# A change to a kernel

A Trainium2 kernel in raw Bass. Each change is traced through the code before it is run; then its result is given, and at the end why.

## The inputs

From the reference program:

~~~python
kernel_name = 'mk_prb_d2_jaxref_r8_d135a6'
~~~

The reference program's inputs, by name, type and shape:

~~~text
L0_attn_x: float32 [4, 512, 128]
L0_attn_Wq: float32 [128, 128]
L0_attn_Wk: float32 [128, 128]
L0_attn_Wv: float32 [128, 128]
L0_attn_Wu: float32 [128, 128]
L0_attn_rel_bias: float32 [511, 8]
L0_ffn_w_gate: float32 [352, 128]
L0_ffn_w_up: float32 [352, 128]
L0_ffn_w_down: float32 [128, 352]
L1_attn_w_cq: float32 [128, 96]
L1_attn_g_qnorm: float32 [96]
L1_attn_w_dq_nope: float32 [96, 512]
L1_attn_w_dq_rope: float32 [96, 1024]
L1_attn_w_ckv: float32 [128, 32]
L1_attn_g_kvnorm: float32 [32]
L1_attn_w_dk_nope: float32 [32, 512]
L1_attn_w_dv: float32 [32, 512]
L1_attn_w_krope: float32 [128, 64]
L1_attn_w_imp: float32 [128, 1]
L1_attn_w_selk: float32 [128, 1536]
L1_attn_w_selv: float32 [128, 512]
L1_attn_w_wink: float32 [128, 1536]
L1_attn_w_winv: float32 [128, 512]
L1_attn_w_gate: float32 [128, 3]
L1_attn_w_proj: float32 [512, 128]
L1_ffn_kernel_router_DE: float32 [128, 8]
L1_ffn_kernel_gating_EDF: float32 [8, 128, 256]
L1_ffn_kernel_up_EDF: float32 [8, 128, 256]
L1_ffn_kernel_down_EFD: float32 [8, 256, 128]
~~~

## The kernel

This version passes the check below. Parts that the changes do not touch are left out, as marked.

~~~python
from contextlib import ExitStack
import concourse.bass as bass
from concourse import mybir
ALU = mybir.AluOpType
ACT = mybir.ActivationFunctionType
F32 = mybir.dt.float32
BF16 = mybir.dt.bfloat16
I32 = mybir.dt.int32
AX_X = mybir.AxisListType.X
P = 128
B, S, D = 4, 512, 128
TT = S // P
# ... lines 13 to 19 left out
QB = 16
PIECES = [(0, [(0, 0, 512)]), (1, [(1, 0, 384), (3, 384, 128)]), (2, [(2, 0, 256)])]
H1, NOPE, ROPE, VH = 16, 32, 64, 32
QK = NOPE + ROPE
QL, KVL, KEEP = 96, 32, 32
SCALE = float(QK) ** -0.5
# ... lines 26 to 33 stand in the diff
MAGIC = 1.5 * 2.0 ** 22
EXP_BITS = 0x7F800000
C_ID, C_UT, C_CM, C_HM, C_LT8, C_IO, C_BM, C_END = 0, 128, 256, 384, 392, 456, 488, 616
class Steps:
    def __init__(self, eng, sem, base):
        self.eng, self.sem, self.base, self.n = eng, sem, base, 0
    def link(self, ins):
        self.n += 1
# ... lines 42 to 63 stand in the diff
    def __init__(self, kinds):
        self.kinds, self.offset, at = kinds, {}, 0
        for part, times in PARTS:
            self.offset[part] = at
# ... lines 68 to 71 left out
    def at(self, b, part, g, k=0):
        n = b * self.batch + self.offset[part] + self.upto(part, k)
        return n + (g - 1) * self.upto(part, None) if part == "middle" else n
ALL_KINDS = ACT_READS | DVE_READS
def program(nc, t):
    with ExitStack() as ctx:
        def sb(name, shape, dt=F32):
            return ctx.enter_context(nc.sbuf_tensor(name, shape, dt))
        def sem(name):
            return ctx.enter_context(nc.semaphore(name))
        bank = [ctx.enter_context(nc.psum_tensor(f"bank{i}", [P, 512], F32)) for i in range(8)]
# ... lines 83 to 95 left out
        ident = cst[:, C_ID:C_ID + P]
# ... lines 97 to 101 left out
        rope = sb("rope", [P, 4, TT, ROPE])
# ... lines 103 to 106 left out
        w0 = sb("w0", [P, 4, D])
# ... lines 108 to 117 left out
        wwin = sb("wwin", [P, H1, QK + VH])
        wproj = sb("wproj", [P, NG, D])
        wexp = [sb(f"wexp{j}", [P, 3, 2 * P]) for j in range(2)]
        xs = sb("xs", [P, TT, D])
# ... lines 122 to 127 stand in the diff
        mv = sb("mv", [P, TT, 2])
        pause = sb("pause", [P, 1])
        rs = [sb(f"rs{i}", [P, TT, 2]) for i in range(5)]
        QN = TT * FF
# ... lines 132 to 134 left out
        hq = sb("hq", [P, QN])
# ... lines 136 to 146 left out
        sbias = carve(0, [P, 3, 512])
        wt0_ = carve(0, [P, 6, 512])
# ... lines 149 to 155 stand in the diff
        gtmp = sb("gtmp", [P, 8])
        scol = sb("scol", [P, TT])
# ... lines 158 to 165 left out
        k_tok = carve(1, [P, TT, GH, QK])
# ... lines 167 to 186 left out
        probT = sb("probT", [P, 4, 512])
        sums = sb("sums", [P, 2, TT, GH])
# ... lines 189 to 195 stand in the diff
        top = sb("top", [P, TT, 8])
        rk = sb("rk", [P, TT, E, E])
        rk2 = sb("rk2", [P, TT, E, E])
        rank8 = sb("rank8", [P, TT, E])
# ... lines 200 to 204 left out
        names = """w_in cst_in x_in ext_in ext_out bias_in out_done ew_in0 ew_in1 ed_in0 ed_in1
            pool_init dve_setup act_setup pe_setup bias_ok bias_masked wq_ready
            ln_var ln_std xn_ready xq_ready tr_ready xnT_ready proj_ready proj_read k0m_ready v0_ready
            gu_ready sg_done h_part hq_ready s0_ready s0_biased w0_done av0_done hqT_tr hqT_ready
            down_done x1_ready cat_ready srow_ready ss_ready rms_var rms_std vs_ready cn_ready kr_ready cT_tr cT_ready
            mean_ready gl_ready gmax_ready gexp_ready lg_ready pexp_ready wdif_ready wexp_ready issel_ready rank_ready
# ... lines 211 to 217 stand in the diff
        FIRST = 4
        STARTED = """exp_done misc_act misc_dve pt_ready pt_done av_done rope_add x1_part dn_ready""".split()
        misc_all, misc_a, misc_d, ropes = (Tally(k) for k in (ALL_KINDS, ACT_READS, DVE_READS, ROPES))
# ... lines 221 to 223 left out
        def _(sp):
            sp.dma_start(cst[:, :], t["consts"]).then_inc(s["cst_in"], 16)
            sp.dma_start(bias_ext[:, 0:RB], t["rel_bias_T"]).then_inc(s["ext_in"], 16)
            sp.dma_start(rope[:, :, :, :], t["rope_table"]).then_inc(s["cst_in"], 16)
# ... lines 228 to 232 left out
            sp.dma_start(hq[:, 768:768 + FF], t["L0_ffn_w_down"]).then_inc(s["cst_in"], 16)
# ... lines 234 to 249 left out
            for dst, src in loads:
                sp.dma_start(dst, src).then_inc(s["w_in"], 16)
# ... lines 252 to 254 left out
            sp.dma_start(ext_dram, bc(rows.rearrange("h (a n) -> h a n", a=1), [H0, P, EXT])).then_inc(s["ext_out"], 16)
# ... lines 256 to 258 left out
            with sp.Fori(0, B) as b:
                with sp.Fori(0, E // 2) as e2:
                    for j in range(2):
                        n = b * E + e2 * 2 + j
                        src = lambda w: t[w][bass.ds(e2 * 2 + j, 1)]
# ... lines 264 to 273 left out
        def _(pool):
# ... lines 275 to 289 left out
            def rope_rows(rows, table, tt, n, b, part, g):
                k = rows.shape[0]
                half = ROPE // 2
                tab = lambda f, lo, hi: bc(rope[0:k, table + f, tt:tt + 1, lo:hi], [k, GH, hi - lo])
# ... lines 294 to 300 left out
            def mix(b, part, g):
                it = b * NG + (NG if part == "end" else g)
                k = [x[1:] for x in STEPS[part]].index(("REP", 1))
                pool.wait_ge(s["misc_dve"], FIRST + misc_d.at(b, part, g, k + 1))
                pool.tensor_tensor(og[:, 0], og[:, 0], og[:, 1], ALU.add).then_inc(s["pool_step"], 1)
                pool.wait_ge(s["pool_step"], it)
                pool.tensor_tensor(og[:, 0], og[:, 0], og2[:, :], ALU.add).then_inc(s["og_ready"], 1)
            def small(b, part, g):
                n = 0
                for k, (_, kind, tt) in enumerate(STEPS[part]):
# ... lines 311 to 313 left out
                    pool.wait_ge(s["misc_act"], FIRST + misc_a.at(b, part, g, k + 1))
# ... lines 315 to 331 left out
        def _(dve):
            def quantise_op(k, st, src, dst, blocks):
                n = blocks * QB
                v = lambda x: x.rearrange("p (k i) -> p k i", i=QB)
                amax, scale, inv = qs[0][:, 0:blocks], qs[1][:, 0:blocks], qs[2][:, 0:blocks]
                spread = lambda x: bc(x.rearrange("p (k a) -> p k a", a=1), [P, blocks, QB])
                y, m = qy[:, 0:n], qm[:, 0:n]
                if k == 0:
                    st.link(dve.tensor_reduce(amax, v(src), AX_X, ALU.max, apply_absolute_value=True))
                elif k == 1:
                    st.link(dve.tensor_scalar(scale, amax, 1.0 / 6.0, 1e-12, ALU.mult, ALU.max))
                    st.link(dve.reciprocal(inv, scale))
                    st.link(dve.tensor_scalar(inv, inv, 1.0 - 2.0 ** -22, None, ALU.mult))
                elif k == 2:
                    st.link(dve.tensor_tensor(v(y), v(src), spread(inv), ALU.mult))
                elif k == 3:
                    st.link(dve.tensor_scalar(m.bitcast(I32), y.bitcast(I32), EXP_BITS, None, ALU.bitwise_and))
                elif k == 4:
                    st.link(dve.tensor_scalar(m, m, 1.0, MAGIC, ALU.max, ALU.mult))
                elif k == 5:
                    st.link(dve.tensor_tensor(y, y, m, ALU.add))
                elif k == 6:
                    st.link(dve.tensor_tensor(y, y, m, ALU.subtract))
                elif k == 7:
                    return dve.tensor_tensor(v(dst), v(y), spread(scale), ALU.mult)
            def quantise(*what):
# ... lines 358 to 372 stand in the diff
                dve.tensor_copy(pause[:, :], ident[:, 0:1])
                for tt in range(TT):
# ... lines 375 to 384 stand in the diff
            dve.wait_ge(s["cst_in"], 16 * 7)
            dve.tensor_copy(ident_b[:, :], ident)
            dve.tensor_copy(mask_b[:, :], cst[:, C_CM:C_CM + P])
            dve.wait_ge(s["ext_out"], 16)
            quantise(st, hq[:, 0:1120], hq[:, 0:1120], 70).then_inc(s["wq_ready"], 1)
            dve.wait_ge(s["w_in"], 16 * W_LOADS[0])
            dve.tensor_copy(wimp_row[:, :], bc(wimp_col[:, :], [P, P])).then_inc(s["wq_ready"], 1)
            dve.wait_ge(s["bias_masked"], 1)
            dve.wait_ge(s["pool_init"], 5)
            def misc(k, b, part, g, gs):
                _, kind, arg = STEPS[part][k]
                if kind not in DVE_READS:
                    return
                ps = bank[6 + k % 2]
                dve.wait_ge(s["misc_ready"], misc_all.at(b, part, g, k + 1))
                if kind == "REP":
                    dve.wait_ge(s["av_copied"], b * NG + (NG if part == "end" else g))
                    dve.tensor_tensor(og[:, arg], ogr[:, arg], ps[:, :], ALU.mult).then_inc(s["misc_dve"], 1)
                elif kind == "S2T":
                    v = ps[:, :].rearrange("p (a n) -> p a n", n=KEEP)
                    gs.link(dve.tensor_reduce(m2[:, 0, :], v, AX_X, ALU.max))
                    xv = x2[:, :].rearrange("p (a n) -> p a n", n=KEEP)
                    dve.tensor_tensor(xv, v, bc(m2[:, 0, :].rearrange("p (a n) -> p a n", n=1), [P, 16, KEEP]),
                                      ALU.subtract).then_inc(s["misc_dve"], 1)
                elif kind == "PROJ":
                    dve.tensor_tensor(x1[:, :, :], ps[:, :].rearrange("p (t n) -> p t n", t=TT), x1[:, :, :],
                                      ALU.add).then_inc(s["misc_dve"], 1)
            def selected(b, part, g, gs):
                it = b * NG + g
                k = [x[1] for x in STEPS[part]].index("SEL")
                dve.wait_ge(s["misc_act"], FIRST + misc_a.at(b, part, g, k + 1))
                dve.tensor_tensor(vs_blk[:, :, :], sel_row[:, :, QK:], blockmask, ALU.mult).then_inc(s["vs_ready"], 1)
                dve.wait_ge(s["p2_ready"], it + 1)
# ... lines 418 to 423 left out
            def weights(it):
                dve.wait_ge(s["exp_done"], FIRST + it * NCH)
                dve.reciprocal(coef[:, :, :, :], sums[:, :, :, :]).then_inc(s["inv_ready"], 1)
            def probs_out(i, it):
                n = it * NCH + i
                dve.wait_ge(s["pt_ready"], FIRST + n + 1)
                dve.wait_ge(s["av_done"], FIRST + it * (NCH // 2) + (i - 4) // 2 + 1)
                i %= NCH
                dve.tensor_copy(probT[:, i % 4, :], bank[2 + i % 2][:, :]).then_inc(s["pt_done"], 1)
            DVE_GROUP = 4
# ... lines 434 to 473 left out
            def group(b, part, g, st=None):
                it = b * NG + g
                gs = Steps(dve, s["dve_group"], it * DVE_GROUP)
                for i in range(NCH):
                    n = it * NCH + i
                    if i == 0 and part != "first":
                        weights(it)
                    dve.wait_ge(s["s_ready"], n + 1)
                    dve.wait_ge(s["exp_done"], FIRST + n - 3)
                    for k, (_, _, c0, w) in enumerate(CHUNKS[PAIR[i][1]]):
                        ins = dve.tensor_reduce(nmax[:, i % 4, k:k + 1], bank[i % 2][:, c0:c0 + w], AX_X, ALU.max, negate=True)
                    ins.then_inc(s["max_ready"], 1)
# ... lines 486 to 495 stand in the diff
                        dve.wait_ge(s["av_done"], FIRST + it * (NCH // 2))
# ... lines 497 to 516 stand in the diff
                ins.then_inc(s["k0m_ready"], 1)
                dve.wait_ge(s["proj_read"], b * 5 + 4)
# ... lines 519 to 544 left out
                st.link(dve.tensor_tensor(x1[:, :, :], b4[3], u0[:, :, :], ALU.mult))
                st.link(dve.tensor_tensor(x1[:, :, :], x1[:, :, :], xs[:, :, :], ALU.add))
# ... lines 547 to 575 stand in the diff
                dve.wait_ge(s["gl_ready"], b + 1)
                st.link(dve.tensor_reduce(gtmp[:, 0:1], bank[3][:, 0:3], AX_X, ALU.max))
# ... lines 578 to 592 left out
                for tt in range(1, TT):
                    ins = dve.tensor_tensor(selbefore[:, tt:tt + 1], selbefore[:, tt - 1:tt], issel[:, tt - 1:tt], ALU.add)
# ... lines 595 to 600 stand in the diff
                    ins = dve.tensor_scalar(onehot[:, tt, :], iota, rank[:, tt:tt + 1], issel[:, tt:tt + 1], ALU.is_equal, ALU.mult)
                ins.then_inc(s["onehot_ready"], 1)
                dve.wait_ge(s["selT_tr"], b + 1)
                dve.tensor_copy(selT[:, :, :], bc(bank[3][:, 64:64 + KEEP].rearrange("p (a k) -> p a k", a=1), [P, GH, KEEP])).then_inc(s["pre_done"], 1)
# ... lines 605 to 608 left out
                group(b, "first", 0, st)
# ... lines 610 to 617 stand in the diff
                        dve.wait_ge(s["esg_done"], 2 * n + f + 1)
                        dve.wait_ge(s["dn_ready"], FIRST + n - 1)
                        dve.tensor_tensor(fuse[:, j, f, :], esg[:, f, :], bank[2 + f][:, :], ALU.mult).then_inc(s["fuse_ready"], 1)
                def add_expert(e, j):
                    n = b * E + e
                    dve.wait_ge(s["dn_ready"], FIRST + n + 1)
                    dve.wait_ge(s["x1_part"], FIRST + n)
                    w = (fw[:, :, e:e + 1] if isinstance(e, int) else fw[:, :, bass.ds(e, 1)])
# ... lines 626 to 639 stand in the diff
            for n in range(3):
                act.wait_ge(s["pe_setup"], n + 1)
                v = bank[n][:, 0:384]
                act.activation(wgu_T[:, n, :] if n < 2 else wd_T[:, :, :].rearrange("p c n -> p (c n)"), v, ACT.Copy).then_inc(s["act_setup"], 1)
            def misc(k, b, part, g):
                _, kind, arg = STEPS[part][k]
                if kind not in ACT_READS:
                    return
                ps = bank[6 + k % 2]
                act.wait_ge(s["misc_ready"], misc_all.at(b, part, g, k + 1))
                if kind == "T":
                    h, which = arg
                    dst = {"q": qT, "k": kT, "w": wT}[which]
                    act.activation(dst[:, h, :], ps[0:QK, :], ACT.Copy).then_inc(s["misc_act"], 1)
                elif kind == "Q":
                    act.activation(q_tok[:, arg], ps[:, 0:GH * QK].rearrange("p (h n) -> p h n", h=GH),
                                   ACT.Copy, scale=SCALE).then_inc(s["misc_act"], 1)
                elif kind == "K":
                    v = ps[:, 0:GH * 64].rearrange("p (h n) -> p h n", h=GH)
                    if part != "start":
                        act.wait_ge(s["v_copied"], b * NG + g + 1)
                    act.activation(k_tok[:, arg, :, 0:NOPE], v[:, :, 0:NOPE], ACT.Copy)
                    act.activation(v_next[:, 0, arg, :].rearrange("p (h n) -> p h n", h=GH), v[:, :, NOPE:], ACT.Copy).then_inc(s["misc_act"], 1)
                elif kind == "W":
# ... lines 664 to 669 stand in the diff
                    act.activation(ksT[:, :, :], ps[0:QK, :].rearrange("p (h k) -> p h k", h=GH)[:, :, 0:KEEP], ACT.Copy).then_inc(s["misc_act"], 1)
                elif kind == "TP2":
                    act.activation(p2T[:, :], ps[:, :], ACT.Copy).then_inc(s["misc_act"], 1)
                elif kind == "S2":
                    act.activation(s2[:, :], ps[:, :], ACT.Copy).then_inc(s["misc_act"], 1)
                elif kind == "AV2":
                    if part in ("middle", "last"):
                        act.wait_ge(s["og_ready"], b * NG + g)
                    act.activation(og2[:, :], ps[:, :], ACT.Copy).then_inc(s["misc_act"], 1)
            def sums_out(it):
                act.wait_ge(s["av_done"], FIRST + it * (NCH // 2))
# ... lines 681 to 683 left out
            def weights(it):
                act.wait_ge(s["inv_ready"], it)
                for a in range(2):
                    ins = act.activation(coef_v[:, a, :, :].rearrange("p t (h v) -> p (t h) v", v=VH),
                                         bc(coef[:, a].rearrange("p t (h a) -> p (t h) a", a=1), [P, TT * GH, VH]),
                                         ACT.Copy, scale=gate[:, 2 * a:2 * a + 1])
                ins.then_inc(s["coef_ready"], 1)
            def group(b, part, g):
                it = b * NG + g
                for i in range(NCH):
# ... lines 694 to 700 left out
                    if i == 1 and part != "first":
# ... lines 702 to 714 stand in the diff
                    for k, x in enumerate(STEPS[part]):
# ... lines 716 to 727 stand in the diff
                    act.activation(dst, src, ACT.Silu).then_inc(s["proj_read"], 1)
# ... lines 729 to 739 left out
                for c in range(3):
                    act.wait_ge(s["hqT_tr"], b * 3 + c + 1)
                    k = 128 if c < 2 else 96
# ... lines 743 to 749 stand in the diff
                    src = bank[tt // 2][:, 256 * (tt % 2):256 * (tt % 2) + CAT]
                    act.activation(square[:, tt, 0:QL], src[:, 0:QL], ACT.Square, accum_out=rs[4][:, tt, 0:1])
                    ins = act.activation(square[:, tt, QL:], src[:, QL:P], ACT.Square, accum_out=rs[4][:, tt, 1:2])
                ins.then_inc(s["ss_ready"], 1)
                act.wait_ge(s["rms_var"], b + 1)
                act.activation(rs[1][:, :, :], rs[0][:, :, :], ACT.Sqrt).then_inc(s["rms_std"], 1)
                act.wait_ge(s["cT_tr"], b + 1)
                act.activation(cT[:, :], bank[7][:, :], ACT.Copy).then_inc(s["cT_ready"], 1)
                for k in range(len(STEPS["start"])):
# ... lines 759 to 773 stand in the diff
                        act.wait_ge(s["eg_ready"], 2 * FIRST + n + 1)
                        act.wait_ge(s["fuse_ready"], 2 * FIRST + n - 1)
                        act.activation(esg[:, f, :], bank[f][:, :], ACT.Silu).then_inc(s["esg_done"], 1)
            act.wait_ge(s["x_in"], 16 * (B + 1))
        @block.tensor
        def _(pe):
            def mm(out, l, r, start=True, stop=True):
                return pe.matmul(out, l, r, start=start, stop=stop, skip_group_check=True)
# ... lines 782 to 794 left out
            def misc(k, b, part, g):
                steps = STEPS[part]
                _, kind, arg = steps[k]
                ps = bank[6 + k % 2]
                free = k if k < 2 else k - 1
                pe.wait_ge(s["misc_act"], FIRST + misc_a.at(b, part, g, free))
                pe.wait_ge(s["misc_dve"], FIRST + misc_d.at(b, part, g, free))
# ... lines 802 to 811 left out
                elif kind == "T":
                    h, which = arg
                    last = max([j for j, x in enumerate(steps[:k]) if x[1] == {"q": "Q", "k": "K", "w": "W"}[which]], default=-1)
                    pe.wait_ge(s["misc_act"], FIRST + misc_a.at(b, part, g, last + 1))
                    pe.wait_ge(s["rope_add"], FIRST + ropes.at(b, part, g, last + 1))
                    if part == "start" and which == "k":
                        pe.wait_ge(s["kr_ready"], b + 1)
# ... lines 819 to 824 stand in the diff
                elif kind == "TKS":
                    pe.wait_ge(s["misc_act"], FIRST + misc_a.at(b, part, g, k))
                    pe.wait_ge(s["rope_add"], FIRST + ropes.at(b, part, g, k))
                    for h in range(GH):
                        ins = pe.transpose(ps[0:QK, h * P:(h + 1) * P], sel_row[:, h, 0:QK], ident)
                elif kind == "S2":
                    pe.wait_ge(s["misc_act"], FIRST + misc_a.at(b, part, g, k))
                    for h in range(GH):
                        ins = mm(ps[h * KEEP:(h + 1) * KEEP, :], ksT[:, h, :], qT[:, h, :])
                elif kind == "S2T":
                    pe.wait_ge(s["misc_act"], FIRST + misc_a.at(b, part, g, k))
                    for tt in range(TT):
                        ins = pe.transpose(ps[:, tt * P:(tt + 1) * P], s2[:, tt * P:(tt + 1) * P], ident)
                elif kind == "TP2":
                    pe.wait_ge(s["p2_scaled"], b * NG + g + 1)
                    for tt in range(TT):
                        ins = pe.transpose(ps[:, tt * P:(tt + 1) * P], x2[:, tt * P:(tt + 1) * P], ident)
                elif kind == "AV2":
                    pe.wait_ge(s["misc_act"], FIRST + misc_a.at(b, part, g, k))
                    pe.wait_ge(s["vs_ready"], b * NG + g + 1)
                    ins = mm(ps[:, :], vs_blk[:, :, :].rearrange("p h v -> p (h v)"), p2T[:, :])
                elif kind == "REP":
                    pe.wait_ge(s["coef_ready"], b * NG + (NG if part == "end" else g))
                    for tt in range(TT):
                        ins = mm(ps[:, tt * P:(tt + 1) * P], coef_v[:, arg, tt, :], ident)
                elif kind == "PROJ":
                    pe.wait_ge(s["og_ready"], b * NG + (NG if part == "end" else g))
# ... lines 852 to 855 left out
            def probs_T(i, n):
                pe.wait_ge(s["exp_done"], FIRST + n)
                pe.wait_ge(s["pt_done"], FIRST + n - 2)
                for k in range(4):
                    ins = pe.transpose(bank[2 + i % 2][:, k * P:(k + 1) * P], prob[:, i % 2, k * P:(k + 1) * P], ident)
                ins.then_inc(s["pt_ready"], 1)
            def values(i, it):
                pe.wait_ge(s["pt_done"], FIRST + it * NCH + i + 2)
                i %= NCH
                for a, q, c0, w in CHUNKS[PAIR[i][1]]:
                    for k in range(w // P):
                        for j in range(2):
                            h = PAIR[i + j][0]
                            ins = mm(bank[4 + a][h * VH:(h + 1) * VH, q * P:(q + 1) * P], v_now[:, a, k, h * VH:(h + 1) * VH],
                                     probT[:, (i + j) % 4, c0 + k * P:c0 + (k + 1) * P], k == 0, k == w // P - 1)
                ins.then_inc(s["av_done"], 1)
            def group(b, part, g):
# ... lines 873 to 882 stand in the diff
                    for a, q, c0, w in CHUNKS[PAIR[i][1]]:
                        keys = (kT, wT)[a]
                        mm(bank[i % 2][:, c0:c0 + w], qT[:, h, q * P:(q + 1) * P], keys[:, h, 0:w], True, False)
# ... lines 886 to 889 left out
                    if i % 2 and (i >= 3 or part != "first"):
                        if i == 3:
                            pe.wait_ge(s["v_copied"], it + 1)
                            if part != "first":
                                pe.wait_ge(s["av_copied"], it)
                        values(i - 3, it)
# ... lines 896 to 925 stand in the diff
                        pe.wait_ge(s["h_part"], b * TT + tt - 1)
                    mm(bank[5 + tt % 2][:, 0:FF], xqT[:, tt * P:(tt + 1) * P], wgu_T[:, 0, 0:FF])
                    mm(bank[7 if tt % 2 else 2][:, 0:FF], xqT[:, tt * P:(tt + 1) * P], wgu_T[:, 1, 0:FF]).then_inc(s["gu_ready"], 1)
# ... lines 929 to 957 left out
                for tt in range(TT):
                    for c in range(3):
                        k = 128 if c < 2 else 96
                        ins = mm(bank[2][:, tt * P:(tt + 1) * P], hqT[0:k, c, tt * P:(tt + 1) * P], wd_T[0:k, c, :], c == 0, c == 2)
                ins.then_inc(s["down_done"], 1)
                pe.wait_ge(s["xn_ready"], b * 2 + 2)
# ... lines 964 to 970 stand in the diff
                mm(bank[2][:, :], wimp_row[:, :], xnT[:, :]).then_inc(s["srow_ready"], 1)
                pe.wait_ge(s["mean_ready"], b + 1)
                mm(bank[3][:, 0:3], mean_rep[:, :], wgate[:, :]).then_inc(s["gl_ready"], 1)
                pe.wait_ge(s["cn_ready"], b + 1)
                for tt in range(TT):
# ... lines 976 to 982 stand in the diff
                mm(bank[3][:, 8:8 + TT], ones[:, :], selbefore[:, :], False, True).then_inc(s["rank_ready"], 1)
                pe.wait_ge(s["onehot_ready"], b + 1)
# ... lines 985 to 996 stand in the diff
                    for f in range(2):
                        pe.wait_ge(s["fuse_ready"], 2 * FIRST + 2 * n + f - 1)
                        mm(bank[f][:, :], wexp[j][:, 0, f * P:(f + 1) * P], xnT[:, :])
                        mm(bank[2 + f][:, :], wexp[j][:, 1, f * P:(f + 1) * P], xnT[:, :]).then_inc(s["eg_ready"], 1)
                def down(e, j):
                    n = b * E + e
                    pe.wait_ge(s[f"ed_in{j}"], (n - j) * 8 + 16)
                    pe.wait_ge(s["fuse_ready"], 2 * FIRST + 2 * n + 2)
                    pe.wait_ge(s["x1_part"], FIRST + n - 1)
                    for tt in range(TT):
                        for f in range(2):
# ... lines 1008 to 1021 stand in the diff
        "L1_attn_g_kvnorm", "L1_attn_w_dk_nope", "L1_attn_w_dv", "L1_attn_w_krope", "L1_attn_w_imp", "L1_attn_w_selk",
# ... lines 1023 to 1061 left out
~~~

## The check

Each version is built for the chip and then run in the instruction-level simulator with its race detector on. The run must end, and the outputs must be finite and agree with the reference within bounds. A version can fail by a data race, a semaphore race, a deadlock, NaN or inf, wrong values, a read of memory that it has not written, or a refusal by the build. The simulator fills memory that was never written with NaN and refuses most reads of bytes that still belong to an earlier tile.

## Change 1, to the kernel above

~~~diff
--- before.py
+++ after.py
@@ -26,8 +26,8 @@
 GH = 4
 NG = H1 // GH
 CAT = QL + KVL + ROPE + 8
-CHUNKS = [[(0, 3, 0, 512)], [(1, 3, 0, 512)],
-          [(0, 2, 0, 384), (0, 0, 384, 128)], [(1, 2, 0, 384), (1, 0, 384, 128)],
+CHUNKS = [[(0, 3, 0, 512)], [(0, 2, 0, 384), (0, 0, 384, 128)],
+          [(1, 3, 0, 512)], [(1, 2, 0, 384), (1, 0, 384, 128)],
           [(0, 1, 0, 256), (1, 1, 256, 256)]]
 NCH = len(CHUNKS) * GH
 E, EF = 8, 256
@@ -42,22 +42,23 @@
         ins.then_inc(self.sem, 1)
         self.eng.wait_ge(self.sem, self.base + self.n)
 PAIR = [(2 * (i // (2 * len(CHUNKS))) + i % 2, i // 2 % len(CHUNKS)) for i in range(NCH)]
-OWN = [(0, "SEL", 0), (0, "T", (2, "q")), (1, "T", (2, "k")), (2, "T", (3, "q")), (2, "T", (2, "w")), (3, "T", (3, "k")),
-       (3, "T", (3, "w")), (4, "TKS", 0), (5, "S2", 0), (7, "S2T", 0), (10, "TP2", 0), (12, "AV2", 0)]
-AHEAD = [(5, "Q", 0), (6, "Q", 1), (7, "Q", 2), (8, "Q", 3), (9, "W", 0), (10, "W", 1), (11, "W", 2), (12, "W", 3),
-         (13, "K", 0), (13, "K", 1), (14, "K", 2), (14, "K", 3),
-         (15, "T", (0, "q")), (15, "T", (1, "q")), (16, "T", (0, "w")), (16, "T", (1, "w")), (17, "T", (0, "k")), (17, "T", (1, "k"))]
-BEFORE = [(4, "REP", 0), (6, "REP", 1), (11, "PROJ", 0)]
+OWN = [(0, "SEL", 0), (0, "T", (2, "q")), (1, "T", (2, "k")), (1, "T", (0, "w")), (2, "T", (1, "w")), (3, "T", (3, "q")),
+       (3, "T", (2, "w")), (4, "T", (3, "k")), (4, "T", (3, "w")), (5, "TKS", 0), (6, "S2", 0), (8, "S2T", 0), (11, "TP2", 0), (14, "AV2", 0)]
+AHEAD = [(7, "Q", 0), (8, "Q", 1), (9, "Q", 2), (10, "Q", 3), (11, "W", 0), (12, "W", 1), (13, "W", 2), (14, "W", 3),
+         (15, "K", 0), (15, "K", 1), (16, "K", 2), (16, "K", 3),
+         (17, "T", (0, "q")), (17, "T", (1, "q")), (18, "T", (0, "k")), (18, "T", (1, "k"))]
+BEFORE = [(5, "REP", 0), (7, "REP", 1), (12, "PROJ", 0)]
+NEXT_ROW = [(12, "XN", 0), (18, "XQ", 0)]
 STEPS = {
-    "start": ([(0, k, tt) for k in "QKW" for tt in range(TT)]
-              + [(0, "T", (h, k)) for k in "qkw" for h in range(2)]),
+    "start": ([(0, k, tt) for k in "QWK" for tt in range(TT)]
+              + [(0, "T", (h, k)) for k in "qk" for h in range(2)]),
     "first": sorted(OWN + AHEAD, key=lambda x: x[0]),
     "middle": sorted(BEFORE + OWN + AHEAD, key=lambda x: x[0]),
-    "last": sorted(BEFORE + OWN, key=lambda x: x[0]),
+    "last": sorted(BEFORE + OWN + NEXT_ROW, key=lambda x: x[0]),
     "end": [(NCH, "REP", 0), (NCH, "REP", 1), (NCH, "PROJ", 0)],
 }
 PARTS = [("start", 1), ("first", 1), ("middle", NG - 2), ("last", 1), ("end", 1)]
-ACT_READS = {"T", "Q", "K", "W", "SEL", "TKS", "TP2", "AV2", "S2"}
+ACT_READS = {"T", "Q", "K", "W", "SEL", "TKS", "TP2", "AV2", "S2", "XN", "XQ"}
 DVE_READS = {"S2T", "REP", "PROJ"}
 ROPES = {"Q", "W", "SEL"}
 class Tally:
@@ -122,6 +123,7 @@
         x1 = sb("x1", [P, TT, D])
         xn = sb("xn", [P, TT, D])
         xnT = sb("xnT", [P, S])
+        xn0T = sb("xn0T", [P, S])
         xq = sb("xq", [P, TT * D])
         xqT = sb("xqT", [P, S])
         stat = sb("stat", [P, TT, 6])
@@ -149,7 +151,7 @@
         wt0 = lambda h, j, a, z: wt0_[:, h * 3 + j, a:z]
         cn = sb("cn", [P, TT, P])
         cT = sb("cT", [P, S])
-        kr = sb("kr", [P, 3, ROPE])
+        kr = sb("kr", [P, 3, 2, ROPE])
         mean_col = sb("mean_col", [P, 2])
         mean_rep = sb("mean_rep", [P, P])
         gate = sb("gate", [P, 3])
@@ -189,7 +191,7 @@
         coef = sb("coef", [P, 2, TT, GH])
         coef_v = qy[:, 0:2 * TT * P].rearrange("p (a t n) -> p a t n", a=2, t=TT)
         ogr = qm[:, 0:2 * S].rearrange("p (a n) -> p a n", a=2)
-        s2 = sb("s2", [P, S])
+        s2 = hq[:, 0:S]
         og = sb("og", [P, 2, S])
         lg = sb("lg", [P, TT, E])
         pr = sb("pr", [P, TT, E])
@@ -211,7 +213,7 @@
             onehot_ready selT_tr pre_done misc_ready misc_act misc_dve rope_mul rope_add
             v_copied s_ready max_ready exp_done pt_ready pt_done av_done p2_ready c2_ready
             av_copied og_ready p2_scaled inv_ready coef_ready eg_ready esg_done fuse_ready dn_ready
-            dve_step dve_group x1_part pool_step""".split()
+            dve_step dve_front dve_group x1_part pool_step""".split()
         s = {n: sem(n) for n in names}
         def bc(ap, shape):
             return ap.broadcast_to(shape)
@@ -358,15 +360,15 @@
                 for k in range(8):
                     ins = quantise_op(k, *what)
                 return ins
-            def inv_sqrt(st, var, n, b, which, ready, std):
+            def inv_sqrt(st, n, count, std):
                 k = lambda i: rs[i][:, :, 0:n]
-                dve.wait_ge(s[std], which)
+                dve.wait_ge(s[std], count)
                 st.link(dve.reciprocal(k(2), k(1)))
                 st.link(dve.tensor_tensor(k(3), k(2), k(2), ALU.mult))
                 st.link(dve.tensor_tensor(k(3), k(3), k(0), ALU.mult))
                 st.link(dve.tensor_scalar(k(3), k(3), -0.5, 1.5, ALU.mult, ALU.add))
                 st.link(dve.tensor_tensor(k(4), k(2), k(3), ALU.mult))
-            def layernorm(st, src, b, which):
+            def ln_variance(st, src):
                 for tt in range(TT):
                     ins = dve.bn_stats(stat[:, tt, :], src[:, tt, :])
                 st.link(ins)
@@ -375,10 +377,24 @@
                     ins = dve.bn_aggr(mv[:, tt, :], stat[:, tt, :])
                 st.link(ins)
                 dve.tensor_scalar(rs[0][:, :, 0:1], mv[:, :, 1:2], LN_EPS, None, ALU.add).then_inc(s["ln_var"], 1)
-                inv_sqrt(st, rs[0], 1, b, b * 2 + which, "ln_var", "ln_std")
+            def ln_rows(st, src, n):
+                inv_sqrt(st, 1, n, "ln_std")
                 for tt in range(TT):
                     ins = dve.tensor_scalar(xn[:, tt, :], src[:, tt, :], mv[:, tt, 0:1], rs[4][:, tt, 0:1], ALU.subtract, ALU.mult)
                 ins.then_inc(s["xn_ready"], 1)
+            DVE_FRONT = 16
+            def front(i, n, st):
+                if i == 5:
+                    dve.wait_ge(s["x_in"], n * 16 + 16)
+                    ln_variance(st, xs)
+                if i == 9:
+                    ln_rows(st, xs, 2 * n + 1)
+                if 10 <= i < 18:
+                    if i == 10:
+                        dve.wait_ge(s["xn_ready"], 2 * n + 1)
+                    ins = quantise_op(i - 10, st, xn[:, :, :].rearrange("p t d -> p (t d)"), xq[:, :], S // QB)
+                    if i == 17:
+                        ins.then_inc(s["xq_ready"], 1)
             st = Steps(dve, s["dve_setup"], 0)
             dve.wait_ge(s["ext_in"], 16)
             dve.tensor_copy(bias_ext[:, RB:], bc(bias_ext[:, RB - 1:RB], [H0, 1024 - RB])).then_inc(s["bias_ok"], 1)
@@ -486,10 +502,12 @@
                     for k, x in enumerate(STEPS[part]):
                         if x[0] == i:
                             misc(k, b, part, g, gs)
-                    if i == 8:
+                    if i == 9:
                         selected(b, part, g, gs)
                     if part == "first":
                         router(i, b, st)
+                    if part == "last":
+                        front(i, b + 1, st)
                     if i > 0 or part != "first":
                         probs_out(i - 1, it)
                     if i == 1:
@@ -497,20 +515,13 @@
                         dve.wait_ge(s["misc_act"], FIRST + misc_a.at(b, part, g))
                         dve.tensor_copy(v_now[:, :, :, :], v_next[:, :, :, :]).then_inc(s["v_copied"], 1)
                 return gs
-            def end(b):
-                it = b * NG + NG
-                gs = Steps(dve, s["dve_group"], it * DVE_GROUP)
-                probs_out(-1, it)
-                weights(it)
-                for k in range(len(STEPS["end"])):
-                    misc(k, b, "end", None, gs)
-            DVE_STEPS = 96
+            fr = Steps(dve, s["dve_front"], 0)
+            for i in range(NCH):
+                front(i, 0, fr)
+            assert fr.n == DVE_FRONT, fr.n
+            DVE_STEPS = 76
             with dve.Fori(0, B) as b:
                 st = Steps(dve, s["dve_step"], b * DVE_STEPS)
-                dve.wait_ge(s["x_in"], b * 16 + 16)
-                layernorm(st, xs, b, 1)
-                dve.wait_ge(s["xn_ready"], b * 2 + 1)
-                quantise(st, xn[:, :, :].rearrange("p t d -> p (t d)"), xq[:, :], S // QB).then_inc(s["xq_ready"], 1)
                 dve.wait_ge(s["proj_read"], b * 5 + 2)
                 for h in range(H0):
                     ins = dve.tensor_scalar(k0m[:, h, :], k0T[:, :], headmask[:, h:h + 1], None, ALU.mult)
@@ -547,29 +558,21 @@
                 dve.wait_ge(s["down_done"], b + 1)
                 dve.tensor_tensor(x1[:, :, :], x1[:, :, :], b4[2], ALU.add).then_inc(s["x1_ready"], 1)
                 dve.wait_ge(s["x1_ready"], b + 1)
-                layernorm(st, x1, b, 2)
-                dve.wait_ge(s["xnT_ready"], b * 3 + 3)
+                ln_variance(st, x1)
+                ln_rows(st, x1, b * 2 + 2)
+                dve.wait_ge(s["xnT_ready"], b + 3)
                 st.link(dve.tensor_reduce(mean_col[:, 0:1], xnT[:, :], AX_X, ALU.add))
                 st.link(dve.tensor_scalar(mean_col[:, 1:2], mean_col[:, 0:1], 1.0 / S, None, ALU.mult))
                 dve.tensor_copy(mean_rep[:, :], bc(mean_col[:, 1:2], [P, P])).then_inc(s["mean_ready"], 1)
                 dve.wait_ge(s["ss_ready"], b + 1)
                 dve.tensor_scalar(rs[0][:, :, 0:1], rs[4][:, :, 0:1], 1.0 / QL, RMS_EPS, ALU.mult, ALU.add)
                 dve.tensor_scalar(rs[0][:, :, 1:2], rs[4][:, :, 1:2], 1.0 / KVL, RMS_EPS, ALU.mult, ALU.add).then_inc(s["rms_var"], 1)
-                inv_sqrt(st, rs[0], 2, b, b + 1, "rms_var", "rms_std")
+                inv_sqrt(st, 2, b + 1, "rms_std")
                 cat = lambda tt: bank[tt // 2][:, 256 * (tt % 2):256 * (tt % 2) + CAT]
                 for tt in range(TT):
                     dve.scalar_tensor_tensor(cn[:, tt, 0:QL], cat(tt)[:, 0:QL], rs[4][:, tt, 0:1], gnorm[:, 0:QL], ALU.mult, ALU.mult)
                     ins = dve.scalar_tensor_tensor(cn[:, tt, QL:], cat(tt)[:, QL:P], rs[4][:, tt, 1:2], gnorm[:, QL:], ALU.mult, ALU.mult)
                 ins.then_inc(s["cn_ready"], 1)
-                half = ROPE // 2
-                for tt in range(TT):
-                    src = cat(tt)[:, P:P + ROPE]
-                    dve.scalar_tensor_tensor(kr[:, 0, :], src, 1.0 / H1, rope[:, 2, tt, :], ALU.mult, ALU.mult)
-                    dve.scalar_tensor_tensor(kr[:, 1, 0:half], src[:, half:], 1.0 / H1, rope[:, 3, tt, 0:half], ALU.mult, ALU.mult)
-                    st.link(dve.scalar_tensor_tensor(kr[:, 1, half:], src[:, 0:half], 1.0 / H1, rope[:, 3, tt, half:], ALU.mult, ALU.mult))
-                    st.link(dve.tensor_tensor(kr[:, 2, :], kr[:, 0, :], kr[:, 1, :], ALU.add))
-                    ins = dve.tensor_copy(k_tok[:, tt, :, NOPE:], bc(kr[:, 2:3, :], [P, GH, ROPE]))
-                ins.then_inc(s["kr_ready"], 1)
                 for tt in range(TT):
                     ins = dve.tensor_copy(lg[:, tt, :], cat(tt)[:, P + ROPE:])
                 st.link(ins)
@@ -595,6 +598,17 @@
                     if tt < TT - 1:
                         st.link(ins)
                 ins.then_inc(s["issel_ready"], 1)
+                half = ROPE // 2
+                for k in range(2):
+                    src = bank[k][:, :].rearrange("p (t n) -> p t n", t=2)[:, :, P:P + ROPE]
+                    tab = rope[:, :, 2 * k:2 * k + 2, :]
+                    dve.scalar_tensor_tensor(kr[:, 0], src, 1.0 / H1, tab[:, 2], ALU.mult, ALU.mult)
+                    dve.scalar_tensor_tensor(kr[:, 1, :, 0:half], src[:, :, half:], 1.0 / H1, tab[:, 3, :, 0:half], ALU.mult, ALU.mult)
+                    st.link(dve.scalar_tensor_tensor(kr[:, 1, :, half:], src[:, :, 0:half], 1.0 / H1, tab[:, 3, :, half:], ALU.mult, ALU.mult))
+                    st.link(dve.tensor_tensor(kr[:, 2], kr[:, 0], kr[:, 1], ALU.add))
+                    for tt in range(2):
+                        ins = dve.tensor_copy(k_tok[:, 2 * k + tt, :, NOPE:], bc(kr[:, 2, tt:tt + 1, :], [P, GH, ROPE]))
+                ins.then_inc(s["kr_ready"], 1)
                 dve.wait_ge(s["rank_ready"], b + 1)
                 st.link(dve.tensor_copy(rank[:, :], bank[3][:, 8:8 + TT]))
                 for tt in range(TT):
@@ -610,8 +624,7 @@
                 assert st.n == DVE_STEPS, st.n
                 with dve.Fori(1, NG - 1) as g:
                     group(b, "middle", g)
-                group(b, "last", NG - 1)
-                end(b)
+                group(b, "last", NG - 1, Steps(dve, s["dve_front"], b * DVE_FRONT + DVE_FRONT))
                 def fuses(e, j):
                     n = b * E + e
                     for f in range(2):
@@ -626,14 +639,21 @@
                     for tt in range(TT):
                         ins = dve.scalar_tensor_tensor(x1[:, tt, :], b4[4 + j][:, tt, :], w[:, tt, :], x1[:, tt, :], ALU.mult, ALU.add)
                     ins.then_inc(s["x1_part"], 1)
+                it = b * NG + NG
+                gs = Steps(dve, s["dve_group"], it * DVE_GROUP)
+                probs_out(-1, it)
+                weights(it)
                 fuses(0, 0)
-                with dve.Fori(0, E // 2 - 1) as e2:
+                misc(0, b, "end", None, gs)
+                misc(1, b, "end", None, gs)
+                fuses(1, 1)
+                misc(2, b, "end", None, gs)
+                add_expert(0, 0)
+                with dve.Fori(1, E // 2) as e2:
+                    fuses(e2 * 2, 0)
+                    add_expert(e2 * 2 - 1, 1)
                     fuses(e2 * 2 + 1, 1)
                     add_expert(e2 * 2, 0)
-                    fuses(e2 * 2 + 2, 0)
-                    add_expert(e2 * 2 + 1, 1)
-                fuses(E - 1, 1)
-                add_expert(E - 2, 0)
                 add_expert(E - 1, 1)
         @block.scalar
         def _(act):
@@ -664,6 +684,10 @@
                     v = ps[:, :].rearrange("p (h n) -> p h n", h=GH)
                     act.activation(w_tok[:, arg], v[:, :, 0:QK], ACT.Copy)
                     act.activation(v_next[:, 1, arg, :].rearrange("p (h n) -> p h n", h=GH), v[:, :, QK:], ACT.Copy).then_inc(s["misc_act"], 1)
+                elif kind == "XN":
+                    act.activation(xn0T[:, :], ps[:, :], ACT.Copy).then_inc(s["misc_act"], 1)
+                elif kind == "XQ":
+                    act.activation(xqT[:, :], ps[:, :], ACT.Copy).then_inc(s["misc_act"], 1)
                 elif kind == "SEL":
                     act.activation(sel_row[:, :, :], ps[:, :].rearrange("p (h n) -> p h n", h=GH), ACT.Copy).then_inc(s["misc_act"], 1)
                 elif kind == "TKS":
@@ -702,13 +726,16 @@
                         sums_out(it)
                     if i == 2 and part != "first":
                         weights(it)
+                    if i == 6 and part == "last":
+                        act.wait_ge(s["ln_var"], b * 2 + 3)
+                        act.activation(rs[1][:, :, 0:1], rs[0][:, :, 0:1], ACT.Sqrt).then_inc(s["ln_std"], 1)
                     if i == 7 and part == "first":
                         act.wait_ge(s["lg_ready"], b + 1)
                         act.activation(pr[:, :, :], lg[:, :, :], ACT.Exp).then_inc(s["pexp_ready"], 1)
                     if i == 11 and part == "first":
                         act.wait_ge(s["wdif_ready"], b + 1)
                         act.activation(tw[2][:, :], tw[1][:, :], ACT.Exp).then_inc(s["wexp_ready"], 1)
-                    if i == 7:
+                    if i == 8:
                         k = [x[1] for x in STEPS[part]].index("S2T")
                         act.wait_ge(s["misc_dve"], FIRST + misc_d.at(b, part, g, k + 1))
                         act.activation(p2[:, :], x2[:, :], ACT.Exp).then_inc(s["p2_ready"], 1)
@@ -716,12 +743,12 @@
                         if x[0] == i:
                             misc(k, b, part, g)
             act.dma_start(xs[:, :, :], t["L0_attn_x"][0].rearrange("(t p) d -> p t d", p=P)).then_inc(s["x_in"], 16)
+            act.wait_ge(s["ln_var"], 1)
+            act.activation(rs[1][:, :, 0:1], rs[0][:, :, 0:1], ACT.Sqrt).then_inc(s["ln_std"], 1)
+            for n, dst in enumerate((xn0T, xqT)):
+                act.wait_ge(s["tr_ready"], n + 1)
+                act.activation(dst[:, :], bank[6 + n][:, :], ACT.Copy).then_inc(s["xnT_ready"], 1)
             with act.Fori(0, B) as b:
-                act.wait_ge(s["ln_var"], b * 2 + 1)
-                act.activation(rs[1][:, :, 0:1], rs[0][:, :, 0:1], ACT.Sqrt).then_inc(s["ln_std"], 1)
-                for n, dst in enumerate((xnT, xqT)):
-                    act.wait_ge(s["tr_ready"], b * 3 + n + 1)
-                    act.activation(dst[:, :], bank[6 + n][:, :], ACT.Copy).then_inc(s["xnT_ready"], 1)
                 for n, dst in enumerate((q0T[:, :], k0T[:, :], k0[:, :, :], v0[:, :, :], u0[:, :, :])):
                     act.wait_ge(s["proj_ready"], b * 5 + n + 1)
                     src = bank[n][:, :] if n < 2 else b4[n]
@@ -743,7 +770,7 @@
                     act.activation(hqT[0:k, c, :], bank[5 + c][0:k, :], ACT.Copy).then_inc(s["hqT_ready"], 1)
                 act.wait_ge(s["ln_var"], b * 2 + 2)
                 act.activation(rs[1][:, :, 0:1], rs[0][:, :, 0:1], ACT.Sqrt).then_inc(s["ln_std"], 1)
-                act.wait_ge(s["tr_ready"], b * 3 + 3)
+                act.wait_ge(s["tr_ready"], b + 3)
                 act.activation(xnT[:, :], bank[6][:, :], ACT.Copy).then_inc(s["xnT_ready"], 1)
                 act.wait_ge(s["cat_ready"], b + 1)
                 for tt in range(TT):
@@ -759,15 +786,13 @@
                     misc(k, b, "start", None)
                 act.wait_ge(s["gmax_ready"], b + 1)
                 act.activation(gtmp[:, 4:7], gtmp[:, 1:4], ACT.Exp).then_inc(s["gexp_ready"], 1)
+                act.dma_start(xs[:, :, :], t["x_next"][bass.ds(b, 1)].rearrange("a (t p) d -> p (a t) d", p=P)).then_inc(s["x_in"], 16)
                 group(b, "first", 0)
                 with act.Fori(1, NG - 1) as g:
                     group(b, "middle", g)
                 group(b, "last", NG - 1)
                 sums_out(b * NG + NG)
                 weights(b * NG + NG)
-                for k in range(len(STEPS["end"])):
-                    misc(k, b, "end", None)
-                act.dma_start(xs[:, :, :], t["x_next"][bass.ds(b, 1)].rearrange("a (t p) d -> p (a t) d", p=P)).then_inc(s["x_in"], 16)
                 with act.Fori(0, E) as e:
                     for f in range(2):
                         n = (b * E + e) * 2 + f
@@ -819,6 +844,10 @@
                     src = {"q": q_tok, "k": k_tok, "w": w_tok}[which]
                     for tt in range(TT):
                         ins = pe.transpose(ps[0:QK, tt * P:(tt + 1) * P], src[:, tt, h, :], ident)
+                elif kind in ("XN", "XQ"):
+                    pe.wait_ge(s["xn_ready" if kind == "XN" else "xq_ready"], b * 2 + 3 if kind == "XN" else b + 2)
+                    for tt in range(TT):
+                        ins = pe.transpose(ps[:, tt * P:(tt + 1) * P], xn[:, tt, :] if kind == "XN" else xq[:, tt * P:(tt + 1) * P], ident)
                 elif kind == "SEL":
                     ins = mm(ps[:, :], selT[:, :, :].rearrange("p a k -> p (a k)"),
                              wsel[:, bass.ds(g * GH, GH), :].rearrange("p h n -> p (h n)"))
@@ -873,10 +902,13 @@
                 steps = STEPS[part]
                 it = b * NG + g
                 own = max(k for k, x in enumerate(steps) if x[1] == "T" and x[2][0] >= 2) + 1
+                ws = [x[1:] for x in steps].index(("T", (1, "w"))) + 1
                 pe.wait_ge(s["misc_act"], FIRST + misc_a.at(b, part, g))
                 for i in range(NCH):
                     n = it * NCH + i
                     h = PAIR[i][0]
+                    if i == 4:
+                        pe.wait_ge(s["misc_act"], FIRST + misc_a.at(b, part, g, ws))
                     if i == NCH // 2:
                         pe.wait_ge(s["misc_act"], FIRST + misc_a.at(b, part, g, own))
                     pe.wait_ge(s["exp_done"], FIRST + n - 1)
@@ -896,30 +928,25 @@
                     for k, x in enumerate(steps):
                         if x[0] == i:
                             misc(k, b, part, g)
-            def end(b):
-                it = b * NG + NG
-                probs_T(NCH - 1, it * NCH)
-                values(-2, it)
-                for k in range(len(STEPS["end"])):
-                    misc(k, b, "end", None)
+            pe.wait_ge(s["xn_ready"], 1)
+            for tt in range(TT):
+                ins = pe.transpose(bank[6][:, tt * P:(tt + 1) * P], xn[:, tt, :], ident)
+            ins.then_inc(s["tr_ready"], 1)
+            pe.wait_ge(s["xq_ready"], 1)
+            for tt in range(TT):
+                ins = pe.transpose(bank[7][:, tt * P:(tt + 1) * P], xq[:, tt * P:(tt + 1) * P], ident)
+            ins.then_inc(s["tr_ready"], 1)
+            pe.wait_ge(s["xnT_ready"], 2)
             with pe.Fori(0, B) as b:
-                pe.wait_ge(s["xn_ready"], b * 2 + 1)
-                pe.wait_ge(s["misc_dve"], FIRST + misc_d.at(b, "start", None))
-                for tt in range(TT):
-                    ins = pe.transpose(bank[6][:, tt * P:(tt + 1) * P], xn[:, tt, :], ident)
-                ins.then_inc(s["tr_ready"], 1)
-                pe.wait_ge(s["xq_ready"], b + 1)
-                for tt in range(TT):
-                    ins = pe.transpose(bank[7][:, tt * P:(tt + 1) * P], xq[:, tt * P:(tt + 1) * P], ident)
-                ins.then_inc(s["tr_ready"], 1)
-                pe.wait_ge(s["xnT_ready"], b * 3 + 1)
+                pe.wait_ge(s["misc_act"], FIRST + misc_a.at(b, "start", None))
+                pe.wait_ge(s["x1_part"], FIRST + b * E - 1)
                 for n in range(2):
-                    mm(bank[n][:, :], w0[:, n, :], xnT[:, :]).then_inc(s["proj_ready"], 1)
+                    mm(bank[n][:, :], w0[:, n, :], xn0T[:, :]).then_inc(s["proj_ready"], 1)
                 for n, w in ((2, 1), (3, 2), (4, 3)):
                     for tt in range(TT):
-                        ins = mm(bank[n][:, tt * P:(tt + 1) * P], xnT[:, tt * P:(tt + 1) * P], w0[:, w, :])
+                        ins = mm(bank[n][:, tt * P:(tt + 1) * P], xn0T[:, tt * P:(tt + 1) * P], w0[:, w, :])
                     ins.then_inc(s["proj_ready"], 1)
-                pe.wait_ge(s["xnT_ready"], b * 3 + 2)
+                pe.wait_ge(s["x1_part"], FIRST + b * E)
                 pe.wait_ge(s["proj_read"], b * 5 + 3)
                 for tt in range(TT):
                     if tt >= 2:
@@ -964,7 +991,7 @@
                 for tt in range(TT):
                     ins = pe.transpose(bank[6][:, tt * P:(tt + 1) * P], xn[:, tt, :], ident)
                 ins.then_inc(s["tr_ready"], 1)
-                pe.wait_ge(s["xnT_ready"], b * 3 + 3)
+                pe.wait_ge(s["xnT_ready"], b + 3)
                 for tt in range(TT):
                     ins = mm(bank[tt // 2][:, 256 * (tt % 2):256 * (tt % 2) + CAT], xnT[:, tt * P:(tt + 1) * P], wcat[:, :])
                 ins.then_inc(s["cat_ready"], 1)
@@ -976,7 +1003,8 @@
                     ins = pe.transpose(bank[7][:, tt * P:(tt + 1) * P], cn[:, tt, :], ident)
                 ins.then_inc(s["cT_tr"], 1)
                 pe.wait_ge(s["cT_ready"], b + 1)
-                for k in range(len(STEPS["start"])):
+                start = len(STEPS["start"])
+                for k in range(start - 4):
                     misc(k, b, "start", None)
                 pe.wait_ge(s["issel_ready"], b + 1)
                 mm(bank[3][:, 8:8 + TT], utri, issel[:, :], True, False)
@@ -985,12 +1013,13 @@
                 for tt in range(TT):
                     ins = mm(bank[3][:, 64:64 + KEEP], xn[:, tt, :], onehot[:, tt, :], tt == 0, tt == TT - 1)
                 ins.then_inc(s["selT_tr"], 1)
+                for k in range(start - 4, start):
+                    misc(k, b, "start", None)
                 pe.wait_ge(s["pre_done"], b + 1)
                 group(b, "first", 0)
                 with pe.Fori(1, NG - 1) as g:
                     group(b, "middle", g)
                 group(b, "last", NG - 1)
-                end(b)
                 def gate_up(e, j):
                     n = b * E + e
                     pe.wait_ge(s[f"ew_in{j}"], (n - j) * 16 + 32)
@@ -1008,14 +1037,20 @@
                             ins = mm(bank[4 + j][:, tt * P:(tt + 1) * P], fuse[:, j, f, tt * P:(tt + 1) * P],
                                      wexp[j][:, 2, f * P:(f + 1) * P], f == 0, f == 1)
                     ins.then_inc(s["dn_ready"], 1)
+                it = b * NG + NG
+                probs_T(NCH - 1, it * NCH)
+                values(-2, it)
                 gate_up(0, 0)
-                with pe.Fori(0, E // 2 - 1) as e2:
+                misc(0, b, "end", None)
+                misc(1, b, "end", None)
+                gate_up(1, 1)
+                misc(2, b, "end", None)
+                down(0, 0)
+                with pe.Fori(1, E // 2) as e2:
+                    gate_up(e2 * 2, 0)
+                    down(e2 * 2 - 1, 1)
                     gate_up(e2 * 2 + 1, 1)
                     down(e2 * 2, 0)
-                    gate_up(e2 * 2 + 2, 0)
-                    down(e2 * 2 + 1, 1)
-                gate_up(E - 1, 1)
-                down(E - 2, 0)
                 down(E - 1, 1)
 _INS = ["L0_attn_x", "L0_attn_Wq", "L0_attn_Wk", "L0_attn_Wv", "L0_attn_Wu", "L0_ffn_w_gate", "L0_ffn_w_up",
         "L0_ffn_w_down", "L1_attn_w_cq", "L1_attn_g_qnorm", "L1_attn_w_dq_nope", "L1_attn_w_dq_rope", "L1_attn_w_ckv",
~~~

### Trace

1. Diff, in order.
- CHUNKS reordered (a=0 chunks first).
- OWN, AHEAD, BEFORE and "start" rescheduled. T (0,w),(1,w) move into the group. NEXT_ROW adds XN and XQ to "last".
- ACT_READS gains XN, XQ.
- New buffer `xn0T`; `kr` becomes [P,3,2,64]; `s2` aliases `hq[:, 0:S]`; new semaphore `dve_front`.
- `layernorm` is split into `ln_variance` and `ln_rows`. `front` spreads next-row norm and quantise over DVE i=5..17.
- `selected` moves to i==9.
- DVE prologue runs `front`; DVE_STEPS goes 96 to 76. The kr block is batched and moved after `issel_ready`.
- DVE `end` is removed; its steps interleave with experts 0 and 1.
- ACT: XN/XQ copies, Sqrt at i==6, Exp p2 at i==8, prologue copies, `xs` DMA moved before group "first", end misc loop gone.
- PE: XN/XQ transposes, waits at i==4, prologue, batch-start waits, start T steps after `selT_tr`, end interleaved.

2. Step counts. `ln_variance` links 2, `inv_sqrt` 5, quantise k=0..6 gives 1+3+5=9. The sum 16 equals DVE_FRONT. In the batch, 96-16=80; kr goes from 4*2 to 2*2 links, giving 76. Both asserts hold.

3. LayerNorm semaphores. `ln_var` counts: prologue 1, x1 norm 2b+2, "last" 2b+3. ACT at i==6 waits `b * 2 + 3`; DVE at i==9 waits `ln_std` at 2(b+1)+1=2b+3. XN waits `xn_ready` 2b+3, XQ waits `xq_ready` b+2 (prologue 1, batch b gives b+2). `tr_ready` and `xnT_ready` are 2 after the prologue and b+3 in batch b. All agree.

4. Does the earlier `xs` load overwrite bytes still needed? ACT waits `gmax_ready` b+1 first, which DVE raises after the x1 sum with `xs` and after its self-wait on `x1_ready`. `front(i, b+1)` waits x_in (b+2)*16, and load b brings it to (b+2)*16. Row b+1 remains in `xs` until its own x1 sum. Correct.

5. Does quantise in "last" trample `coef_v` (qy) or `ogr` (qm)? The qy write is k=2 at i=12, the qm write k=3 at i=13. REP 0 and 1 are at i=5 and 7, and DVE waits `misc_ready` for both, so PE has read coef_v by then. The next ACT writer, `sums_out`, waits `av_done` from `values(-2, it)`; PE issues that after XQ, which waited `xq_ready`. The last reads of y and m are therefore over.

6. `s2` on `hq`. Setup and hqT transposes of hq are finished before ACT's S2 write, since ACT waited `hqT_tr`. The next batch's hq write follows DVE's S2T wait on `misc_ready` at i=8 of "last". Ordered.

7. wT timing. PAIR gives chunk i//2%5; a=1 is first met at i=4. ACT copies T (1,w) at i=2; PE waits for ws at i==4. Their source `w_tok` is from the previous part: `last` = -1 gives waits for every earlier ACT copy and rope. AHEAD W writes begin at i=11. S2 at 6 needs qT heads 2,3, transposed at i=0 and 3. Fine.

8. Cycle through p2? PE issues S2T at i=8, S2 was at 6. ACT runs the i==8 wait before its own i=8 misc steps, but in the sorted list S2T precedes Q 1, so PE reaches it without that copy. DVE then reads `p2_ready` at 9. No cycle.

9. Start T steps. ACT runs all 16 start misc steps before the gexp activation; PE issues the last 4 only after `onehot_ready`. If DVE waited `gexp_ready` before `issel_ready`, that would be a cycle. The DVE lines 578-592 and 605-608 are left out, so this cannot be decided and carries no weight. T k waits `kr_ready`, which DVE raises before its `rank_ready` wait. The kr operands are [P,2,64] against [P,2,64]; banks 0 and 1 are untouched until group "first", which waits `pre_done`.

10. PE batch start. `x1_part` FIRST+b*E-1 covers expert 6 (bank 4); FIRST+b*E covers expert 7 (bank 5) and the DVE reads of banks 6 and 7 before it. Banks 0-3 are covered by down(7)'s `fuse_ready` wait. The experts read `xnT`, now untouched because the row projections use `xn0T`. The removed `misc_dve` wait is replaced adequately.

11. End on PE, banks. down(0,0) writes bank 4, where the AV sums lay; PE's REP waited `coef_ready`, which ACT raises after `sums_out`. Closed.

12. End on DVE. The new order is fuses(0,0), REP 0, REP 1, fuses(1,1), then `misc(2, b, "end", None, gs)` and directly `add_expert(0, 0)`. PROJ writes `x1[:, :, :]` and increments only `misc_dve`. The first instruction of add_expert reads and writes `x1[:, 0, :]`. Is there a wait between them that implies PROJ has completed?
- `dve.wait_ge(s["x1_part"], FIRST + n)` with n=b*E: at b=0 it is 4, the starting value; at b=1 it is 12, reached by the previous batch's last add. It says nothing about PROJ.
- `dve.wait_ge(s["dn_ready"], FIRST + n + 1)`: raised by PE `down(0, 0)`. That waits `ed_in0`, `fuse_ready` 2*FIRST+2n+2 (both fuses of expert 0, issued before PROJ) and `x1_part` FIRST+n-1. Before it, PE ran misc(2), whose waits are `misc_act`, `og_ready` and misc_dve at free=1, that is REP 0; none names PROJ's DVE instruction. PE can finish down(0) while PROJ is running.
- fuses(1,1) also precedes PROJ, so its increments cannot cover it.

13. How did the old order close this? There PROJ preceded fuses(0,0); `fuse_ready` of expert 0 came after PROJ on the in-order DVE, PE waited for it in down(0), and `dn_ready` brought it back. The move removes that chain. The Trainium skill's VectorE page says the DRAIN does not make a same-engine read-after-write safe: with no semaphore between two consecutive DVE ops the tail can be read stale. The kernel itself treats this as needed, with `dve.wait_ge(s["x1_ready"], b + 1)` after its own write and `link` everywhere else.

14. Is it narrowed by time? down(0) is 8 matmuls of 128 columns behind the PROJ matmuls, while PROJ streams 512 fp32 elements with a PSUM operand at about one per cycle. The wait can be met with PROJ in flight. Even met later, no increment connects the two accesses. The later adds wait x1_part FIRST+n, which chains each to the preceding add; only the add of expert 0 is exposed.

15. Remaining places. The loop e2=1..3 runs experts 2..7 in matching order on PE and DVE, with adds 1,2,...,6 and then 7. Space grows by 2048 (xn0T) + 768 (kr) - 2048 (s2) = 768 bytes per partition; small.

16. Weighing. The counts, the front pipeline, the aliases and the bank reuse close. The unseen gexp position is undecided. The x1 hand-over from PROJ to add_expert(0,0) is unordered on every schedule, from batch 0 on. The race detector is expected to report a data race on `x1`.

Verdict before the run: it fails with a data race (chance of passing: 7 in 100).

### Result

The version failed with a data race.

~~~text
RaceCondition: Single-core race (core 0)
READ(x1) without proper synchronization with prior op WRITE(x1) which is DVE instruction #512, but this READ is only synchronized with DVE instructions through #509.
Prior Instruction I-2151 : DVE TensorTensor wait:S[misc_ready]>=R[DVE_tmp_2148] out=[dt.float32@x1_set:[[512, 128], [1, 512]]] in=[dt.float32@bank6_set:[[512, 128], [1, 512]], dt.float32@x1_set:[[512, 128], [1, 512]]] op=AluOpType.add  update:S[misc_dve]++1
Current Instruction I-2156 : DVE TensorScalarPtr wait:S[x1_part]>=R[DVE_tmp_2139] out=[dt.float32@x1_set:[[512, 128], [1, 128]]] in=[dt.float32@bank4_set:[[512, 128], [1, 128]], dt.float32@fw_set:[[32, 128], [1, 1]], dt.float32@x1_set:[[512, 128], [1, 128]]] op0=AluOpType.mult reverse0=False op1=AluOpType.add reverse1=False apply_transpose=False is_tensor_scalar_addr=False is_scalar_tensor_tensor=True is_tensor_tensor_scan=False negate_second_output=False 
~~~

## Trying a fix

Step 12 of the trace found this fault. The message's unsynchronized WRITE(x1), DVE instruction #512 (I-2151), is PROJ, which raises only `misc_dve`. The READ, I-2156, is the first multiply-add of `add_expert(0, 0)`, synchronized with DVE only through #509.

~~~diff
--- before.py
+++ after.py
@@ -649,4 +649,5 @@
                 fuses(1, 1)
                 misc(2, b, "end", None, gs)
+                dve.wait_ge(s["misc_dve"], FIRST + misc_d.at(b, "end", None, 3))
                 add_expert(0, 0)
                 with dve.Fori(1, E // 2) as e2:
~~~

All three "end" steps are DVE reads, so `misc_d.at(b, "end", None, 3)` includes PROJ's own increment, and `FIRST` matches the starting value of `misc_dve`. The adds then begin only after PROJ has completed. The awaited increment is already issued on the same queue, so no cycle arises, and neither space nor a step count changes. Later adds are chained by `x1_part`. What remains is a second fault, likely in left-out lines, that the first stop hid. Chance of passing: 81 in 100.

The patched version passed the check.

The pass confirms that the x1 race is closed and that the added wait ends; the patched version was not run on a chip. The check reported no second fault. The patch cures the fault: step count 3 includes PROJ's own `misc_dve` increment. The body of `upto` is left out; this reading follows the printed use of `k + 1` in `mix`, which waits for REP 1 in the same way, and the pass agrees with it. `add_expert(0, 0)` follows directly and needs that result, so no independent DVE work is held back and no part of the change is lost. The printed later adds need no such wait.

## Why change 1 failed

DVE program order alone does not cover a read after a write; the reader needs a wait on an increment that follows the write's completion, or an explicit drain. The race message and the Trainium skill's VectorE page, which measured stale reads between consecutive dependent ops, support this. Before the change, `fuse_ready` and then `dn_ready` carried PROJ's completion back. Whether this add, held behind PE's `down`, would read stale data on a chip is unclear and not run.

The trace in hindsight. The forecast was right, by the right cause. Steps 12 and 13 decided it, and their chain of waits holds. Only the words "`link` everywhere else" in step 13 are too wide: `front` at `i == 10`, for one, waits on `xn_ready` instead of using `link`. Recounted: 2+5+9 = 16 links, 96-16-4 = 76, 2048+768-2048 = 768 bytes, `x1_part` 4 and 12.

Step 9 left the position of `gexp_ready` open on left-out lines; the patched version keeps that order and passes, so no such cycle exists. Steps 4 and 11 also lean on left-out lines, where `gmax_ready` is raised and what `sums_out` copies. Step 14's timing is an estimate, not run.

To carry over. When a write is moved later among instructions of one DVE queue, check that the reader's waits cover, directly or through another engine, an increment on that write or on a later DVE compute instruction, or that an explicit drain stands between, since the old order may have carried it through another engine's semaphore.
